# A change to a kernel

A Trainium2 kernel in raw Bass. Each change is traced through the code before it is run; then its result is given, and at the end why.

## The inputs

From the reference program:

~~~python
kernel_name = 'mk_macaron_d4_jaxref_r8_d9d932'
~~~

The reference program's inputs, by name, type and shape:

~~~text
L0_attn_x: float32 [4, 512, 128]
L0_attn_qkv_w: float32 [384, 128]
L0_attn_qkv_b: float32 [384]
L0_attn_proj_w: float32 [128, 128]
L0_attn_proj_b: float32 [128]
L0_attn_rel_pos_emb: float32 [255, 128]
L0_ffn_gate_w: float32 [8, 128]
L0_ffn_w1: float32 [8, 128, 512]
L0_ffn_b1: float32 [8, 512]
L0_ffn_w2: float32 [8, 512, 128]
L0_ffn_b2: float32 [8, 128]
L1_attn_Wq1: float32 [64, 128]
L1_attn_Wk1: float32 [64, 128]
L1_attn_Wq2: float32 [128, 128]
L1_attn_Wk2: float32 [128, 128]
L1_attn_Wv: float32 [128, 128]
L1_attn_Wo: float32 [128, 128]
L1_attn_bo: float32 [128]
L1_ffn_gate_weight: float32 [8, 128]
L1_ffn_w_gate: float32 [8, 64, 128]
L1_ffn_w_up: float32 [8, 64, 128]
L1_ffn_w_down: float32 [8, 128, 64]
L1_ffn_ws_gate: float32 [128, 128]
L1_ffn_ws_up: float32 [128, 128]
L1_ffn_ws_down: float32 [128, 128]
L2_attn_W_in: float32 [128, 256]
L2_attn_b_in: float32 [256]
L2_attn_W_out: float32 [128, 128]
L2_attn_b_out: float32 [128]
L2_ffn_w_gate: float32 [8, 128]
L2_ffn_w_in: float32 [8, 512, 128]
L2_ffn_w_out: float32 [8, 128, 512]
L3_attn_ln_gamma: float32 [128]
L3_attn_ln_beta: float32 [128]
L3_attn_W_qkv: float32 [384, 128]
L3_attn_b_qkv: float32 [384]
L3_attn_W_out: float32 [128, 128]
L3_attn_b_out: float32 [128]
L3_ffn_wg: float32 [128, 8]
L3_ffn_w1: float32 [8, 128, 512]
L3_ffn_b1: float32 [8, 512]
L3_ffn_w2: float32 [8, 512, 128]
L3_ffn_b2: float32 [8, 128]
~~~

## The kernel

This version passes the check below. Parts that the changes do not touch are left out, as marked.

~~~python
from contextlib import ExitStack
import concourse.bass as bass
from concourse import mybir
from concourse.bass import IndirectOffsetOnAxis
F32 = mybir.dt.float32
BF16 = mybir.dt.bfloat16
F16 = mybir.dt.float16
U32 = mybir.dt.uint32
ALU = mybir.AluOpType
ACT = mybir.ActivationFunctionType
AX = mybir.AxisListType.X
P = 128
B, T, D = 4, 512, 128
TOKENS = B * T
TILES = TOKENS // P
GROUP = T // P
E = 8
HID = 512
CH = HID // P
HEADS, HD = 16, 8
EPS = 1e-5
# ... lines 22 to 27 left out
    def sem(n):
        g.spent.append((name, g.nc.alloc_semaphore(f"{name}_{n}")))
        return g.spent[-1][1]
# ... lines 31 to 34 left out
    g.spent[:] = [(name, s) for name, s in g.spent if name in kept]
class LayerNormSems:
    def __init__(self, sem, twice=False, gate=None):
        self.stats, self.moments, self.var_eps = sem("ln_stats"), sem("ln_moments"), sem("ln_var_eps")
        self.rstd, self.xn = sem("ln_rstd"), sem("ln_rows")
        self.xnt_psum, self.xnt = sem("ln_rows_transposed"), sem("ln_columns")
        self.twice = twice
        self.gate = gate
# ... lines 43 to 50 stand in the diff
def ln_tile_stats(g, v, s, b, src=None):
    src = g.x if src is None else src
    for i in range(GROUP * b, GROUP * (b + 1)):
        g.nc.vector.bn_stats(g.stats[:, i, :], src[:, i, 0:D]).then_inc(s.stats, 1)
def ln_moments(g, v, s, b):
    nc = g.nc
    v.wait_ge(s.stats, GROUP * (b + 1))
    for i in range(GROUP * b, GROUP * (b + 1)):
        nc.vector.bn_aggr(g.moments[:, i, :], g.stats[:, i, :]).then_inc(s.moments, 1)
    v.wait_ge(s.moments, GROUP * (b + 1))
    nc.vector.tensor_scalar(g.var_eps[:, GROUP * b:GROUP * (b + 1)],
                            g.moments[:, GROUP * b:GROUP * (b + 1), 1],
                            EPS, None, ALU.add).then_inc(s.var_eps, 1)
def ln_rstd(g, pool, s, b):
    cols = slice(GROUP * b, GROUP * (b + 1))
    pool.wait_ge(s.var_eps, b + 1)
    g.nc.gpsimd.tensor_tensor(g.rstd[:, cols], g.var_eps[:, cols], g.neg_half[:, cols],
                              ALU.pow).then_inc(s.rstd, 1)
def ln_rows(g, v, s, b, src=None):
    src = g.x if src is None else src
    v.wait_ge(s.rstd, b + 1)
# ... lines 72 to 86 stand in the diff
        pe.wait_ge(s.xnt if s.gate is None else s.logits, b)
    for j in range(GROUP):
        mm = g.nc.tensor.transpose(bank[:, j * P:(j + 1) * P], g.xn[:, GROUP * b + j, 0:D], g.ident[:])
    mm.then_inc(s.xnt_psum, 1)
def ln_columns(g, act, s, b, bank):
    act.wait_ge(s.xnt_psum, b + 1)
    dst = g.xnt[:, b * T:(b + 1) * T]
    if s.twice:
        g.nc.scalar.activation(dst, bank[:], ACT.Identity, bias=g.gamma_beta[:, 1:2], scale=g.gamma_beta[:, 0:1]
                               ).then_inc(s.xnt, 1)
    else:
        g.nc.scalar.copy(dst, bank[:]).then_inc(s.xnt, 1)
# ... lines 99 to 104 left out
        mm = g.nc.tensor.matmul(bank[:, j * E:(j + 1) * E], g.xnt[:, i * P:(i + 1) * P], s.gate, start=True, stop=True)
# ... lines 106 to 112 left out
def ln_columns_and_logits(g, act, s, groups, banks):
    for b in groups:
        ln_columns(g, act, s, b, banks(b))
# ... lines 116 to 124 left out
def write_untaken(g, queue, mixtures):
    for n in mixtures:
        rows = g.dispatched[n]
        queue.dma_start(rows.rearrange("(p j) d -> p j d", p=P),
                        g.untaken[:, None, :].to_broadcast([P, rows.shape[0] // P, D + 1])).then_inc(g.untaken_written[n], 16)
def zero_returned(g, queue, half):
    rows = g.returned[half * TOKENS:(half + 1) * TOKENS, :]
    queue.dma_start(rows.rearrange("(p j) d -> p j d", p=P),
                    g.untaken[:, None, 0:D].to_broadcast([P, TILES, D])).then_inc(g.returned_zeroed, 16)
def setup(g, beside):
    nc = g.nc
    with ExitStack() as ctx:
        sem = semaphores(g, "setup")
        loaded = [sem(f"x_loaded{b}") for b in range(B)]
        small_loaded, made, ident_made, masked = sem("small_loaded"), sem("made"), sem("ident_made"), sem("masks")
        ln = LayerNormSems(sem, gate=g.gates[:, 0, :])
        block = ctx.enter_context(nc.Block(no_gpsimd_drain=True))
        @block.sync
        def _(sp):
# ... lines 144 to 146 left out
            for k, n in enumerate(("l0_gate", "l1_gate", "l2_gate", "l3_gate")):
# ... lines 148 to 162 left out
        def _(act):
# ... lines 164 to 167 left out
            nc.scalar.copy(g.xn[:, :, D], g.token[:, 0:TILES])
        @block.vector
        def _(v):
            nc.vector.memset(g.neg_half[:], -0.5)
# ... lines 172 to 177 left out
            for b in range(B):
                v.wait_ge(loaded[b], 16)
                ln_stats(g, v, ln, b)
                if b >= 1:
                    ln_rows(g, v, ln, b - 1)
# ... lines 183 to 185 left out
        def _(pool):
# ... lines 187 to 206 left out
            for part, unit in enumerate((RelativeBias.UNIT, 1.0)):
                for half in range(2):
                    rows = slice(HALF * half, HALF * half + HALF)
# ... lines 210 to 225 left out
def first_max_step(g, step, scores, best, work, onehot, tie):
    v, tiles = g.nc.vector, scores.shape[1]
# ... lines 228 to 237 left out
class Routing:
    CHOOSE, PLACE = 5, 7
    def __init__(self, g, ctx, name, n, choices, cap):
        sem = semaphores(g, name)
        sb = lambda n, shape, dt=F32: ctx.enter_context(g.nc.sbuf_tensor(f"{name}_{n}", shape, dt))
        self.g, self.choices, self.cap = g, choices, cap
        self.slots, self.dispatched, self.untaken_written = E * cap, g.dispatched[n], g.untaken_written[n]
        self.step, self.chosen, self.counted, self.taken, self.slots_ready, self.scattered = (sem(n) for n in (
            "routing_step", "chosen", "ranks_counted", "ranks_taken", "slots", "scattered"))
        self.steps = 0
        picks = choices * TILES
        self.best, self.tie = sb("best", [P, choices, TILES]), sb("expert_from_last", [P, choices, TILES])
        self.hot = sb("onehot", [P, choices, TILES, E], BF16)
        self.work, self.rest = sb("route_work", [P, GROUP, E]), sb("rest_logits", [P, GROUP, E])
        self.product = sb("rank_products", [P, TILES, E])
        self.base, self.rank, self.keep = sb("base", [P, picks]), sb("rank", [P, picks]), sb("keep", [P, picks])
        self.slot, self.scatter_i = sb("slot", [P, picks]), sb("scatter_i", [P, picks], U32)
# ... lines 255 to 278 left out
    def count(self, pe, b, bank):
# ... lines 280 to 284 left out
        for k in range(GROUP * (b + 1) - 1):
            t = max(0, k + 1 - GROUP * b)
            mm = nc.tensor.matmul(bank[:, t * E:GROUP * E], g.onesb[:],
                                  self.hot[:, 0, k:k + 1, :].to_broadcast([P, GROUP - t, E]),
                                  start=False, stop=k == GROUP * (b + 1) - 2)
        mm.then_inc(self.counted, 1)
    def count_second(self, pe, bank):
        g, nc = self.g, self.g.nc
        for k in range(TILES):
            if k % GROUP == 0:
                pe.wait_ge(self.chosen, 2 * (k // GROUP) + 1)
            nc.tensor.matmul(bank[:, 0:TILES * E], g.onesb[:], self.hot[:, 0, k:k + 1, :].to_broadcast([P, TILES, E]),
# ... lines 297 to 300 left out
        for k in range(TILES - 1):
            mm = nc.tensor.matmul(bank[:, (k + 1) * E:TILES * E], g.onesb[:],
                                  self.hot[:, 1, k:k + 1, :].to_broadcast([P, TILES - 1 - k, E]),
                                  start=False, stop=k == TILES - 2)
        mm.then_inc(self.counted, 1)
    def place_step(self, v, step, c, first, tiles, bank):
        ops = self.g.nc.vector
        nth = (first + tiles) // GROUP + c
        mine, here = slice(c * TILES + first, c * TILES + first + tiles), slice(first, first + tiles)
        self.own_last(v)
        if step == 0:
            self.mark(ops.tensor_scalar(self.base[:, mine], self.tie[:, c, here], -float(self.cap),
                                        float(self.slots) - OUT_OF_BOUNDS, ALU.mult, ALU.add))
        elif step == 1:
            v.wait_ge(self.chosen, self.choices * ((first + tiles) // GROUP - 1) + c + 1)
            v.wait_ge(self.counted, nth)
            ops.tensor_tensor(self.product[:, 0:tiles, :], bank[:, 0:tiles * E].rearrange("p (k e) -> p k e", e=E),
                              self.hot[:, c, here, :], ALU.mult).then_inc(self.taken, 1)
        elif step == 2:
            v.wait_ge(self.taken, nth)
            self.mark(ops.tensor_reduce(self.rank[:, mine], self.product[:, 0:tiles, :], axis=AX, op=ALU.add))
        elif step == 3:
            self.mark(ops.tensor_scalar(self.keep[:, mine], self.rank[:, mine], float(self.cap), None, ALU.is_lt))
        elif step == 4:
            self.mark(ops.tensor_tensor(self.slot[:, mine], self.base[:, mine], self.rank[:, mine], ALU.add))
        elif step == 5:
            self.mark(ops.tensor_tensor(self.slot[:, mine], self.slot[:, mine], self.keep[:, mine], ALU.mult))
# ... lines 328 to 330 left out
    def place(self, v, c, first, tiles, bank):
        for step in range(self.PLACE):
            self.place_step(v, step, c, first, tiles, bank)
    def scatter(self, pool, c, first, tiles, rows):
        if c == 0 and first == 0:
            pool.wait_ge(self.untaken_written, 16)
        pool.wait_ge(self.slots_ready, (first + tiles) // GROUP + c)
        for k in range(first, first + tiles):
            at = c * TILES + k
            self.g.nc.gpsimd.indirect_dma_start(
                out=self.dispatched[0:self.slots, :],
                out_offset=IndirectOffsetOnAxis(ap=self.scatter_i[:, at:at + 1], axis=0),
                in_=rows[:, k, :], in_offset=None,
                bounds_check=self.slots - 1, oob_is_err=False).then_inc(self.scattered, 16)
def moe_capacity(g, name, routing, routed, w1, b1, w2, b2, last=False, twice=False, gate=None, beside=None, prefetch=None,
# ... lines 346 to 349 left out
    sizes = [P] * full + [rest] * (rest > 0)
    nt = len(sizes)
    picks = choices * TILES
    tile_loads = 1 + (rest > 0)
    with ExitStack() as ctx:
        sem = semaphores(g, name)
        sb = lambda n, shape, dt=F32: ctx.enter_context(nc.sbuf_tensor(f"{name}_{n}", shape, dt))
        ln = None if last else LayerNormSems(sem, twice, gate)
# ... lines 358 to 362 left out
        h_psum, h_ready = sem("hidden_psum"), sem("hidden")
        o_psum, o_ready = sem("out_psum"), sem("out_rows")
        stored = [sem("stored0"), sem("stored1")]
        numbered, numbers_ready, added = sem("rows_numbered"), sem("slot_tokens"), sem("added")
        x_stored = sem("x_stored") if last else None
        returned = [sem(f"rows_returned{b}") for b in range(B)]
        xn2 = sb("second_rows", [P, TILES, D + 1]) if choices == 2 else None
        b1_sb = sb("b1", [P, E * CH])
        b2_sb = sb("b2", [P, E, D])
        w1_sb = [sb(f"w1_{i}", [P, HID]) for i in range(2)]
        w2_sb = [sb(f"w2_{i}", [P, CH, D]) for i in range(2)]
        d_sb = [sb(f"slots_{i}", [P, nt, D + 1]) for i in range(2)]
        dt_sb = [sb(f"slot_columns_{i}", [P, cap]) for i in range(2)]
        h_sb = [sb(f"hidden_{i}", [P, CH, cap]) for i in range(2)]
        o_sb = [sb(f"out_{i}", [P, nt, D]) for i in range(2)]
        slot_token = [sb(f"slot_tokens_{i}", [P, nt], U32) for i in range(2)]
        logits = g.logits
        best, keep = routing.best, routing.keep
        expd = sb("expd", [P, TILES, E])
        gates = sb("gates", [P, choices, TILES])
# ... lines 383 to 393 stand in the diff
            if prefetch:
                prefetch.load(sp)
            sp.dma_start(b1_sb[:], b1).then_inc(small_loaded, 16)
            sp.dma_start(b2_sb[:], b2.rearrange("e d -> (e d)").partition_broadcast(P)).then_inc(small_loaded, 16)
            def load_weights(e, i):
                sp.dma_start(w1_sb[i][:], w1[bass.ds(e * P, P), :]).then_inc(w_loaded[i], 16)
                sp.dma_start(w2_sb[i][:], w2[bass.ds(e * HID, HID), :].rearrange("(c p) d -> p c d", p=P)
# ... lines 401 to 413 left out
            with sp.Fori(0, E // 2 - 1) as k:
                for i in range(2):
# ... lines 416 to 418 left out
                    sp.wait_ge(o_psum, 2 * k + i + 1)
                    load_weights(2 * k + i + 2, i)
            for i in range(2):
                sp.wait_ge(stored[i], 16 * nt * (E // 2))
# ... lines 423 to 428 left out
            if last:
# ... lines 430 to 435 left out
        def _(pe):
# ... lines 437 to 441 left out
            def turn_slots(e, i, nth):
                pe.wait_ge(d_loaded[i], 16 * tile_loads * nth)
                for t, n in enumerate(sizes):
                    mm = nc.tensor.transpose(xnt_bank[i][:, t * P:t * P + n], d_sb[i][0:n, t, 0:D], g.ident[0:n, 0:n])
                mm.then_inc(dt_psum, 1)
            def hidden(e, i, nth):
                pe.wait_ge(dt_ready, e + 1)
                pe.wait_ge(w_loaded[i], 32 * nth)
                for c in range(CH):
# ... lines 451 to 463 stand in the diff
                    hidden(2 * k + i, i, k + 1)
                    turn_slots(2 * k + i + 1, 1 - i, k + 1 + i)
                    pe.wait_ge(o_ready, 2 * k + i + 1)
                    output(2 * k + i, i)
            for e in (E - 2, E - 1):
                hidden(e, e % 2, E // 2)
# ... lines 470 to 478 stand in the diff
        @block.scalar
        def _(act):
            if beside:
                beside.load_tiles(act)
            if products:
                products.load(act)
            if choices == 2:
                nc.scalar.copy(xn2[:, :, 0:D], g.xn[:, :, 0:D])
# ... lines 487 to 494 left out
            def hidden(e, i):
                for c in range(CH):
                    act.wait_ge(h_psum, CH * e + c + 1)
                    nc.scalar.activation(h_sb[i][:, c, :], h_bank[c][:, 0:cap], ACT.Relu,
                                         bias=b1_sb[:, bass.ds(e * CH + c, 1)]).then_inc(h_ready, 1)
            copy_columns(0, 0)
            with act.Fori(0, E // 2 - 1) as k:
                for i in range(2):
                    hidden(2 * k + i, i)
                    copy_columns(2 * k + i + 1, 1 - i)
            hidden(E - 2, 0)
            copy_columns(E - 1, 1)
            hidden(E - 1, 1)
            if products:
# ... lines 509 to 515 stand in the diff
            n = [0]
            def after(ins):
                n[0] += 1
                ins.then_inc(route, 1)
                v.wait_ge(route, n[0])
            nc.vector.memset(g.spare[:], 0.0).then_inc(o_ready, 2)
            for b in to_route:
                routing.choose(v, 0, b)
# ... lines 524 to 528 left out
            if choices == 1:
                nc.vector.tensor_tensor(expd[:], logits[:], best[:, 0, :, None].to_broadcast([P, TILES, E]),
                                        ALU.subtract).then_inc(exp_in, 1)
# ... lines 532 to 534 left out
            else:
                nc.vector.tensor_tensor(expd[:, :, 0], best[:, 1, :], best[:, 0, :], ALU.subtract).then_inc(exp_in, 1)
# ... lines 537 to 539 left out
                after(nc.vector.tensor_tensor(gates[:, 1, :], expd[:, :, 0], gates[:, 0, :], ALU.mult))
            after(nc.vector.scalar_tensor_tensor(weight[:], gates[:].rearrange("p k t -> p (k t)"), 0.5, keep[:],
                                                 ALU.mult, ALU.mult))
            v.wait_ge(small_loaded, 32)
            for e in range(E):
                i, nth = e % 2, e // 2 + 1
                if e >= 2:
                    v.wait_ge(stored[i], 16 * nt * (nth - 1))
                v.wait_ge(d_loaded[i], 16 * tile_loads * nth)
# ... lines 549 to 554 stand in the diff
                                            b2_sb[0:rest, e, :], ALU.add)
                nc.vector.tensor_tensor(o_sb[i][:, 0:full, :], o_bank[i][:, 0:full * D].rearrange("p (t d) -> p t d", d=D),
                                        b2_sb[:, e:e + 1, :].to_broadcast([P, full, D]), ALU.add).then_inc(o_ready, 1)
            def add_rows(b):
                v.wait_ge(returned[b], 16 * choices)
                for c in range(choices):
                    if c:
                        v.wait_ge(added, (choices * b + c) * GROUP)
                    for j in range(GROUP * b, GROUP * (b + 1)):
# ... lines 564 to 582 stand in the diff
                routing.scatter(pool, 0, GROUP * b, GROUP, g.xn)
            if choices == 2:
                pool.wait_ge(numbered, 1)
# ... lines 586 to 604 stand in the diff
    wide = chunks * P
    with ExitStack() as ctx:
        sem = semaphores(g, name)
        sb = lambda n, shape, dt=F32: ctx.enter_context(nc.sbuf_tensor(f"{name}_{n}", shape, dt))
        ln = LayerNormSems(sem, gate=gate)
        loaded = sem("weights_loaded")
        scores_done, route = sem("scores_done"), sem("route")
        weights_ready, turned, columns_ready = sem("combine_ready"), sem("combine_turned"), sem("combine_columns")
        g_psum, u_psum, cb_psum, y_psum = sem("gate_psum"), sem("up_psum"), sem("combine_psum"), sem("y_psum")
        silu_done, gated, hidden, summed = sem("silu_done"), sem("gated"), sem("hidden"), sem("summed")
# ... lines 615 to 643 left out
        def _(pe):
            pe.wait_ge(loaded, 48)
            def down(b):
                pe.wait_ge(hidden, chunks * (b + 1))
                if b >= 1:
                    pe.wait_ge(summed, b)
# ... lines 650 to 674 left out
            for k, (b, c) in enumerate(units):
# ... lines 676 to 718 left out
        def _(v):
# ... lines 720 to 740 left out
            nc.vector.tensor_tensor(part(2), combine[:], part(1), ALU.subtract).then_inc(weights_ready, 1)
            def add(b):
                v.wait_ge(y_psum, b + 1)
                rows = g.x[:, GROUP * b:GROUP * (b + 1), :].rearrange("p t d -> p (t d)")
                nc.vector.scalar_tensor_tensor(rows, y_bank[:], 0.5, rows, ALU.mult, ALU.add).then_inc(summed, 1)
                v.wait_ge(summed, b + 1)
            m = 0
            for k, (b, c) in enumerate(units):
# ... lines 749 to 753 left out
                if c < routed:
                    if k >= 2:
                        v.wait_ge(hidden, k - 1)
                    nc.vector.tensor_tensor(prod[:, k % 2, :], silu[:, k % 2, :], u_bank[k % 2][:],
                                            ALU.mult).then_inc(gated, 1)
# ... lines 759 to 761 left out
                    nc.vector.tensor_tensor(dst, prod[:, k % 2, :], cb_bank[:], ALU.mult).then_inc(hidden, 1)
                else:
                    nc.vector.tensor_tensor(dst, silu[:, k % 2, :], u_bank[k % 2][:], ALU.mult).then_inc(hidden, 1)
# ... lines 765 to 778 left out
class ExpertProducts:
    def __init__(self, g, ctx, name, products):
        sem = semaphores(g, name)
        self.g, self.products = g, products
        self.loaded = [sem(f"loaded{i}") for i in range(2)]
        self.product, self.copied = sem("product"), sem("copied")
        self.w_in = ctx.enter_context(g.nc.sbuf_tensor(f"{name}_in", [P, 2, 4 * CH, D], F32))
        self.w_out = ctx.enter_context(g.nc.sbuf_tensor(f"{name}_out", [P, 2, 4 * CH, D], F32))
    def load(self, act):
        a = self.g.a
        for i in range(2):
            rows = slice(i * 4 * HID, (i + 1) * 4 * HID)
            for dst, src in ((self.w_in, a["l2_w_in"]), (self.w_out, a["l2_w_out"])):
                act.dma_start(dst[:, i, :, :], src[rows, :].rearrange("(c p) d -> p c d", p=P)).then_inc(self.loaded[i], 16)
# ... lines 793 to 804 left out
def ffn2(g, name, products, gate=None, prefetch=None):
    nc, a = g.nc, g.a
    with ExitStack() as ctx:
        sem = semaphores(g, name)
        sb = lambda n, shape, dt=F32: ctx.enter_context(nc.sbuf_tensor(f"{name}_{n}", shape, dt))
        ln = LayerNormSems(sem, gate=gate)
        route, partial = sem("route"), sem("partial_sums")
        exp_in, exp_out, y_psum, weighted = sem("exp_in"), sem("exp_out"), sem("y_psum"), sem("weights")
        scaled, halved, summed, added = sem("scaled"), sem("halved"), sem("scaled_summed"), sem("added")
# ... lines 814 to 859 left out
        def _(act):
# ... lines 861 to 866 left out
            for b in range(B):
                if b >= 2:
                    act.wait_ge(added, b - 1)
                for n, u in enumerate(by_act):
                    act.wait_ge(y_psum, len(order) * b + order.index(u) + 1)
                    bank = y_bank[(len(order) * b + order.index(u)) % Y]
                    for e in range(GROUP):
                        nc.scalar.activation(shares[:, b % 2, n, e, :], bank[:, e * D:(e + 1) * D], ACT.Identity,
                                             scale=weight[:, GROUP * b + u[0], u[1] * GROUP + e:u[1] * GROUP + e + 1]
# ... lines 876 to 881 left out
        def _(v):
# ... lines 883 to 890 left out
            nc.vector.tensor_tensor(delta[:], best[:, 1, :], best[:, 0, :], ALU.subtract).then_inc(exp_in, 1)
# ... lines 892 to 900 left out
            sums, last = 0, {}
            def add_unit(turn, e, b):
                nonlocal sums
                for u in turn:
# ... lines 905 to 908 left out
                    if i in last:
                        v.wait_ge(partial, last[i])
                    nc.vector.scalar_tensor_tensor(g.x[:, i, :], y_bank[k % Y][:, e * D:(e + 1) * D],
                                                   weight[:, i, half * GROUP + e:half * GROUP + e + 1], g.x[:, i, :],
                                                   ALU.mult, ALU.add).then_inc(partial, 1)
                    sums += 1
                    last[i] = sums
            def add_shares(b):
                v.wait_ge(summed, b + 1)
                v.wait_ge(partial, (b + 1) * (sum(len(turn) for turn in by_dve) * GROUP))
                tiles = slice(GROUP * b, GROUP * b + len(by_act))
                nc.vector.tensor_tensor(g.x[:, tiles, :], g.x[:, tiles, :], shares[:, b % 2, :, 0, :], ALU.add).then_inc(added, 1)
# ... lines 921 to 933 left out
        def _(pool):
            for b in range(B):
# ... lines 936 to 939 left out
                nc.gpsimd.tensor_tensor(share(0, 1), share(0, 1), share(1, 2), ALU.add).then_inc(summed, 1)
                ln_rstd(g, pool, ln, b)
class RecurrenceWeights:
    def __init__(self, g, ctx):
        sb = lambda n, shape: ctx.enter_context(g.nc.sbuf_tensor(f"rec2_{n}", shape, F32))
        self.g, self.loaded = g, semaphores(g, "rec2")("weights_loaded")
        self.win, self.wout = sb("win", [P, 2 * D]), sb("wout", [P, D])
        self.bin, self.bout = sb("bin", [P, 2]), sb("bout", [P, D])
    def load(self, sp):
        a = self.g.a
        for dst, src in ((self.win, a["l2_win"]), (self.wout, a["l2_wout"]), (self.bin, a["l2_bin"]),
                         (self.bout, a["l2_bout"].partition_broadcast(P))):
            sp.dma_start(dst[:], src).then_inc(self.loaded, 16)
def recurrence2(g, name, weights, gate):
    nc, a = g.nc, g.a
    with ExitStack() as ctx:
        sem = semaphores(g, name)
        sb = lambda n, shape, dt=F32: ctx.enter_context(nc.sbuf_tensor(f"{name}_{n}", shape, dt))
        ln = LayerNormSems(sem, gate=gate)
# ... lines 959 to 999 left out
        def _(act):
            for b in range(B):
# ... lines 1002 to 1006 left out
                nc.scalar.activation(sh[:, b % 2, :], hid_bank[b % 2][:], ACT.Sigmoid, bias=bin_sb[:, 1:2]).then_inc(sig, 1)
# ... lines 1008 to 1016 left out
        def _(v):
# ... lines 1018 to 1022 left out
            def add(b):
                v.wait_ge(y_psum, b + 1)
                rows = g.x[:, GROUP * b:GROUP * (b + 1), :]
# ... lines 1026 to 1028 left out
                nc.vector.tensor_tensor(rows, rows, out[:].rearrange("p (t d) -> p t d", d=D), ALU.add).then_inc(added, 1)
# ... lines 1030 to 1032 left out
            for b in range(B):
# ... lines 1034 to 1036 left out
                nc.vector.scalar_tensor_tensor(drive[:, b % 2, :], silu[:, b % 2, :], 0.1, sg[:, b % 2, :],
                                               ALU.mult, ALU.mult).then_inc(used, 1)
# ... lines 1039 to 1041 left out
                nc.vector.tensor_tensor_scan(states[:, b % 2, :], decay[:], drive[:, b % 2, :], 0.0,
                                             ALU.mult, ALU.add).then_inc(scanned, 1)
# ... lines 1044 to 1062 left out
HALF = 64
# ... lines 1064 to 1066 left out
KR = R1 * R2
# ... lines 1068 to 1072 left out
class RelativeBias:
# ... lines 1074 to 1077 left out
    def __init__(self, g, ctx, name, kq, qk, flips):
        sem = semaphores(g, name)
        sb = lambda n, shape, dt=F32: ctx.enter_context(g.nc.sbuf_tensor(f"{name}_{n}", shape, dt))
        self.g, self.kq, self.qk, self.flips = g, kq, qk, flips
        self.loaded, self.summed, self.less_last, self.split, self.lines_filled = (sem(n) for n in (
            "loaded", "summed", "less_last", "split", "lines_filled"))
        self.turned, self.lined, self.stored, self.tiled = (sem(n) for n in (
            "turned", "lined", "lines_stored", "tiled"))
        self.tables = sb("tables", [P, 3, P])
        self.sums = sb("sums", [P, 3, HEADS])
        self.rest = sb("rest", [P, HEADS])
        self.parts = sb("parts", [P, 3, HEADS], F16)
        self.line = sb("line", [self.ROWS, self.L], F16)
        self.identh = sb("identh", [P, P], F16)
    def load(self, sp):
        a = self.g.a
        for k, src in enumerate((a["l0_rel"], a["l0_rel_back"], a["l0_rel"][P - 1, :].partition_broadcast(P))):
            sp.dma_start(self.tables[:, k, :], src).then_inc(self.loaded, 16)
# ... lines 1096 to 1101 left out
    def sum_heads(self, v):
        nc, parts = self.g.nc, self.parts
        v.wait_ge(self.loaded, 48)
        nc.vector.tensor_reduce(self.sums[:].rearrange("p k h -> p (k h)"),
                                self.tables[:].rearrange("p k (h d) -> p (k h) d", d=HD), axis=AX, op=ALU.add
                                ).then_inc(self.summed, 1)
        v.wait_ge(self.summed, 1)
        nc.vector.tensor_tensor(self.sums[:, 0:2, :], self.sums[:, 0:2, :],
                                self.sums[:, 2:3, :].to_broadcast([P, 2, HEADS]), ALU.subtract).then_inc(self.less_last, 1)
        v.wait_ge(self.less_last, 1)
        nc.vector.tensor_scalar(parts[:, self.HI:self.BACK + 1:self.BACK - self.HI, :], self.sums[:, 0:2, :],
                                1.0 / self.UNIT, None, ALU.mult).then_inc(self.split, 1)
        v.wait_ge(self.split, 1)
        nc.vector.scalar_tensor_tensor(self.rest[:], parts[:, self.HI, :], -self.UNIT, self.sums[:, 0, :],
                                       ALU.mult, ALU.add).then_inc(self.split, 1)
# ... lines 1117 to 1129 left out
    def load_tiles(self, act):
        act.wait_ge(self.stored, 16)
        lines = self.g.bias_lines.tensor
        for half in range(2):
            rows = slice(HALF * half, HALF * half + HALF)
# ... lines 1135 to 1142 left out
class AttentionWeights:
    def __init__(self, g, ctx, kind):
        sb = lambda n, shape: ctx.enter_context(g.nc.sbuf_tensor(f"att{kind}_{n}", shape, F32))
        self.g, self.layer, self.projected_apart = g, f"l{kind}", kind != 1
        self.loaded = semaphores(g, f"att{kind}")("weights_loaded")
        self.wo, self.bo = sb("wo", [P, D]), sb("bo", [P, D])
        if self.projected_apart:
            self.wq, self.wk, self.wv = sb("wq", [P, P]), sb("wk", [P, P]), sb("wv", [P, P])
            self.bq, self.bk, self.bv = sb("bq", [P, 1]), sb("bk", [P, 1]), sb("bv", [P, D])
            self.loads = 16 * 8
        else:
            self.wqk = sb("wqk", [P, T])
            self.loads = 16 * 3
    def load(self, sp):
# ... lines 1157 to 1162 left out
        for dst, src in pairs + [(self.wo, part("wo")), (self.bo, part("bo").partition_broadcast(P))]:
            sp.dma_start(dst[:], src).then_inc(self.loaded, 16)
def attention(g, name, kind, weights, gate, bias=None, routing=None):
# ... lines 1166 to 1168 left out
    scale = HD ** -0.5 if split else KR ** -0.5
# ... lines 1170 to 1184 left out
    with ExitStack() as ctx:
        sem = semaphores(g, name)
        sb = lambda n, shape, dt=F32: ctx.enter_context(nc.sbuf_tensor(f"{name}_{n}", shape, dt))
        if kind == 0:
            bias_kq, bias_qk, flips = bias
        ln = LayerNormSems(sem, gate=gate)
# ... lines 1191 to 1201 left out
        o_psum, o_copied, t_psum, t_norm = sem("context_psum"), sem("context"), sem("context_turned"), sem("context_rows")
# ... lines 1203 to 1222 left out
        else:
            wqk = weights.wqk
            pj = sb("pj", [P, 2, GROUP, T])
            outer = sb("outer", [P, 2, 2, GROUP, P])
# ... lines 1227 to 1234 left out
        o_bank, misc_bank = g.bank[6], g.bank[7]
# ... lines 1236 to 1252 left out
        def _(sp):
            def write_side(b, side, rows, done):
                dst = g.terms[b % 2][side]
                times = ((0, 0, 3), (3, 1, 2), (5, 2, 1)) if side == 0 else ((0, 0, 3), (3, 0, 2), (5, 0, 1))
                for at, part, n in times:
                    if side == 0:
                        src = parts[rows, 0, part:part + 1, :].to_broadcast([rows.stop - rows.start, n, T])
                    else:
                        src = parts[rows, 1, 0:n, :]
                    sp.dma_start(dst[at:at + n, rows, :].rearrange("j r t -> r j t"), src).then_inc(done, 16)
# ... lines 1263 to 1335 left out
        def _(pe):
# ... lines 1337 to 1361 left out
            def rows_bias(G, p, u):
                k, c0, pair = G * X + p * U + u, 0, PAIRS * (G % GROUPS) + p
                for t in row_units[u]:
# ... lines 1365 to 1374 left out
                    else:
                        for r in range(2):
                            mm = nc.tensor.matmul(dst(r), g.identb[:], g.mask_qk[:], start=False, stop=True,
                                                  skip_group_check=True)
# ... lines 1379 to 1400 left out
            def columns_bias(G, p, u):
                c0, pair = 0, PAIRS * (G % GROUPS) + p
                for s in units[u]:
                    w, last = min(2 * P, width[s]), s == units[u][-1]
                    for n in range(BIAS_PARTS):
                        for chunk in range(2):
                            for r in range(2):
                                half, end = slice(HALF * r, HALF * r + HALF), last and n == BIAS_PARTS - 1 and chunk == 1
                                mm = nc.tensor.matmul(g.psum[:, cols_bank + r, c0:c0 + w], flips[half, n, chunk, :],
                                                      bias_kq[half, pair, chunk, n, 0:w], start=False, stop=end,
                                                      skip_group_check=True)
# ... lines 1412 to 1421 left out
            def context_step(G, s):
# ... lines 1423 to 1433 left out
                if s == GROUP - 1:
                    mm.then_inc(o_psum, 1)
# ... lines 1436 to 1573 left out
        def _(act):
            def exponentials(G, x):
                p, u = divmod(x, U)
                w = sum(width[s] for s in units[u])
                for r in range(2):
                    act.wait_ge(cols_psum, 2 * (G * X + x) + r + 1)
                    if G >= 2 and x == 0 and r == 0:
                        act.wait_ge(o_psum, G - 1)
# ... lines 1582 to 1600 left out
            def take_qk(b, side):
# ... lines 1602 to 1604 left out
                nc.scalar.activation(rest[:, side, :], misc_bank[:], ACT.Identity, bias=(bq_scaled, bk)[side][:, 0:1],
                                     scale=(scale, 1.0)[side]).then_inc(taken, 1)
# ... lines 1607 to 1838 left out
        def _(pool):
# ... lines 1840 to 1868 left out
            def add_bias(b):
                rows = g.x[:, GROUP * b:GROUP * (b + 1), :]
# ... lines 1871 to 1918 left out
class Shared:
    def __init__(self, nc, a, out):
        sb = lambda n, shape, dt=F32: nc.alloc_sbuf_tensor(n, shape, dt)
        self.nc = nc
        self.a, self.out = a, out
        self.spent = []
        self.x = sb("x_rows", [P, TILES, D])
        self.xn = sb("normalised_rows", [P, TILES, D + 1])
        self.xnt = sb("normalised_columns", [P, TOKENS])
        self.gates = sb("gates", [P, 4, E])
        self.logits = sb("logits", [P, TILES, E])
        self.gamma_beta = sb("gamma_beta", [P, 2])
        self.untaken = sb("untaken", [P, D + 1])
        self.token_i = sb("token_numbers_i", [P, 2 * TILES], U32)
        self.token = sb("token_numbers", [P, 2 * TILES])
        self.expert_selector = sb("expert_selector", [P, E // 2, P], BF16)
        self.stats = sb("stats", [P, TILES, 6])
        self.moments = sb("moments", [P, TILES, 2])
        self.var_eps = sb("var_eps", [P, TILES])
        self.rstd = sb("rstd", [P, TILES])
        self.neg_half = sb("neg_half", [P, TILES])
        self.ident = sb("ident", [P, P])
        self.identb = sb("identb", [P, P], BF16)
        self.onesb = sb("onesb", [P, P], BF16)
        self.beforeb = sb("beforeb", [P, P], BF16)
        self.mask_kq = sb("mask_kq", [P, P], BF16)
        self.mask_qk = sb("mask_qk", [P, P], BF16)
        self.rev = sb("rev", [P, TILES, E])
        self.tie = sb("tie", [P, TILES])
        self.spare = sb("spare", [P, 1])
        self.psum = nc.alloc_psum_tensor("psum", [P, 8, T], F32)
        self.bank = [self.psum[:, i, :] for i in range(8)]
        self.terms = [[nc.dram_tensor(f"score_terms{i}_{side}", (TERMS, P, T), BF16).ap() for side in range(2)]
                      for i in range(2)]
        self.bias_lines = nc.dram_tensor("bias_lines", (RelativeBias.ROWS, RelativeBias.L), F16).ap()
        self.dispatched = [nc.dram_tensor(f"dispatched{n}", (slots, D + 1), F32).ap()
                           for n, slots in enumerate((E * CAP0, E * CAP0, E * CAP3, E * CAP3))]
        self.returned = nc.dram_tensor("returned", (2 * TOKENS, D), F32).ap()
        self.untaken_written = [nc.alloc_semaphore(f"untaken_written{n}") for n in range(4)]
        self.returned_zeroed = nc.alloc_semaphore("returned_zeroed")
def program(nc, a, out, wanted=range(12)):
# ... lines 1960 to 1964 left out
    with nc.sbuf_tensor("products2", [P, 2, 4 * D], F32) as products:
        with ExitStack() as routes:
            first, second = route(routes, 0, "route0_0", 1, CAP0), route(routes, 1, "route0_1", 1, CAP0)
            with ExitStack() as ctx:
                weights = AttentionWeights(g, ctx, 0)
                bias_kq = ctx.enter_context(nc.sbuf_tensor("bias_kq", [P, HEADS // 2, 2, BIAS_PARTS, 2 * P], F16))
                bias_qk = ctx.enter_context(nc.sbuf_tensor("bias_qk", [P, HEADS // 2, 2, 2 * P], F16))
                flips = ctx.enter_context(nc.sbuf_tensor("flips", [P, 2, 2, P], F16))
                with ExitStack() as beside:
                    bias = RelativeBias(g, beside, "bias", bias_kq, bias_qk, flips)
# ... lines 1975 to 2015 left out
    for layer, w, bias, wo, bo in (("l0", "L0_attn_qkv_w", "L0_attn_qkv_b", "L0_attn_proj_w", "L0_attn_proj_b"),
                                   ("l3", "L3_attn_W_qkv", "L3_attn_b_qkv", "L3_attn_W_out", "L3_attn_b_out")):
# ... lines 2018 to 2050 left out
~~~

## The check

Each version is built for the chip and then run in the instruction-level simulator with its race detector on. The run must end, and the outputs must be finite and agree with the reference within bounds. A version can fail by a data race, a semaphore race, a deadlock, NaN or inf, wrong values, a read of memory that it has not written, or a refusal by the build. The simulator fills memory that was never written with NaN and refuses most reads of bytes that still belong to an earlier tile.

## Change 1, to the kernel above

~~~diff
--- before.py
+++ after.py
@@ -43,8 +43,7 @@
         if gate is not None:
             self.logits_psum, self.logits = sem("ln_logits_psum"), sem("ln_logits")
         if twice:
-            self.outer = LayerNormSems(lambda n: sem("outer_" + n))
-            self.summed = sem("ln_summed")
+            self.inner_var, self.affine = sem("ln_inner_var"), sem("ln_affine")
 def ln_stats(g, v, s, b, src=None):
     ln_tile_stats(g, v, s, b, src)
     ln_moments(g, v, s, b)
@@ -72,15 +71,43 @@
     for i in range(GROUP * b, GROUP * (b + 1)):
         g.nc.vector.tensor_scalar(g.xn[:, i, 0:D], src[:, i, 0:D], g.moments[:, i, 0:1],
                                   g.rstd[:, i:i + 1], ALU.subtract, ALU.mult).then_inc(s.xn, 1)
-def ln_outer(g, v, s, b):
-    ln_rows(g, v, s.outer, b)
-    v.wait_ge(s.outer.xn, GROUP * (b + 1))
-    tiles = slice(GROUP * b, GROUP * (b + 1))
-    g.nc.vector.tensor_tensor(g.x[:, tiles, :], g.x[:, tiles, :], g.xn[:, tiles, 0:D], ALU.add).then_inc(s.summed, 1)
-    ln_stats(g, v, s, b, src=g.xn)
-def ln_inner(g, v, s, b):
-    v.wait_ge(s.summed, b + 1)
-    ln_rows(g, v, s, b, src=g.xn)
+class TwofoldNorm:
+    def __init__(self, g, sb, s):
+        self.g, self.s = g, s
+        self.var, self.rstd = sb("ln_var_pair", [P, 2, TILES]), sb("ln_rstd_pair", [P, 2, TILES])
+        self.factor, self.shift = sb("ln_factor", [P, TILES]), sb("ln_shift", [P, TILES])
+    def stats(self, v, b):
+        g, nc, s, cols = self.g, self.g.nc, self.s, slice(GROUP * b, GROUP * (b + 1))
+        ln_tile_stats(g, v, s, b)
+        v.wait_ge(s.stats, GROUP * (b + 1))
+        for i in range(GROUP * b, GROUP * (b + 1)):
+            nc.vector.bn_aggr(g.moments[:, i, :], g.stats[:, i, :]).then_inc(s.moments, 1)
+        v.wait_ge(s.moments, GROUP * (b + 1))
+        nc.vector.tensor_scalar(self.var[:, 0, cols], g.moments[:, cols, 1], EPS, None, ALU.add).then_inc(s.var_eps, 1)
+        nc.vector.tensor_scalar(self.var[:, 1, cols], g.moments[:, cols, 1], 1.0 + EPS, EPS * EPS, ALU.mult, ALU.add
+                                ).then_inc(s.inner_var, 1)
+    def roots(self, pool, b):
+        g, s, cols = self.g, self.s, slice(GROUP * b, GROUP * (b + 1))
+        pool.wait_ge(s.var_eps, b + 1)
+        pool.wait_ge(s.inner_var, b + 1)
+        g.nc.gpsimd.tensor_tensor(self.rstd[:, :, cols], self.var[:, :, cols],
+                                  g.neg_half[:, None, cols].to_broadcast([P, 2, GROUP]), ALU.pow).then_inc(s.rstd, 1)
+    def rows(self, v, b):
+        g, nc, s, cols = self.g, self.g.nc, self.s, slice(GROUP * b, GROUP * (b + 1))
+        v.wait_ge(s.rstd, b + 1)
+        for i in range(GROUP * b, GROUP * (b + 1)):
+            nc.vector.tensor_scalar(g.xn[:, i, 0:D], g.x[:, i, :], g.moments[:, i, 0:1], self.rstd[:, 1, i:i + 1],
+                                    ALU.subtract, ALU.mult).then_inc(s.xn, 1)
+        nc.vector.tensor_scalar(self.factor[:, cols], self.rstd[:, 0, cols], 1.0, None, ALU.add).then_inc(s.affine, 1)
+        nc.vector.scalar_tensor_tensor(self.shift[:, cols], g.moments[:, cols, 0], -1.0, self.rstd[:, 0, cols],
+                                       ALU.mult, ALU.mult).then_inc(s.affine, 1)
+    def residual(self, act, b):
+        g, s = self.g, self.s
+        act.wait_ge(s.xn, GROUP * (b + 1))
+        act.wait_ge(s.affine, 2 * (b + 1))
+        for i in range(GROUP * b, GROUP * (b + 1)):
+            g.nc.scalar.activation(g.x[:, i, :], g.x[:, i, :], ACT.Identity, bias=self.shift[:, i:i + 1],
+                                   scale=self.factor[:, i:i + 1])
 def ln_transpose(g, pe, s, b, bank, one_bank=False):
     pe.wait_ge(s.xn, GROUP * (b + 1))
     if one_bank and b >= 1:
@@ -383,11 +410,13 @@
         denom = sb("denom", [P, TILES])
         weight = sb("weight", [P, picks])
         back = sb("back", [P, picks, D])
+        twofold = TwofoldNorm(g, sb, ln) if twice else None
         xnt_bank = [g.bank[0], g.bank[1]]
         rank_bank = g.bank[2:7]
         to_route = range(routed, B)
         h_bank = g.bank[2:6]
         o_bank = g.bank[6:8]
+        last_bank = [g.bank[7], g.bank[6], g.bank[0], g.bank[1]]
         block = ctx.enter_context(nc.Block(no_gpsimd_drain=True))
         @block.sync
         def _(sp):
@@ -451,13 +480,23 @@
                     nc.tensor.matmul(h_bank[c][:, 0:cap], w1_sb[i][:, c * P:(c + 1) * P], dt_sb[i][:],
                                      start=True, stop=True).then_inc(h_psum, 1)
             def output(e, i):
+                for c in range(CH):
+                    pe.wait_ge(h_ready, CH * e + c + 1)
+                    for t, n in enumerate(sizes):
+                        mm = nc.tensor.matmul(o_bank[i][0:n, t * D:(t + 1) * D],
+                                              h_sb[i][:, c, t * P:t * P + n], w2_sb[i][:, c, :],
+                                              start=(c == 0 and t == 0), stop=(c == CH - 1), skip_group_check=True)
+                mm.then_inc(o_psum, 1)
+            def last_output(e, i):
                 pe.wait_ge(h_ready, CH * (e + 1))
                 for t, n in enumerate(sizes):
+                    if t == 1:
+                        pe.wait_ge(o_ready, e + 2)
                     for c in range(CH):
-                        mm = nc.tensor.matmul(o_bank[i][0:n, t * D:(t + 1) * D],
+                        mm = nc.tensor.matmul(last_bank[t][0:n, 0:D],
                                               h_sb[i][:, c, t * P:t * P + n], w2_sb[i][:, c, :],
                                               start=(c == 0), stop=(c == CH - 1))
-                mm.then_inc(o_psum, 1)
+                    mm.then_inc(o_psum, 1)
             turn_slots(0, 0, 1)
             with pe.Fori(0, E // 2 - 1) as k:
                 for i in range(2):
@@ -470,9 +509,10 @@
                 if e == E - 2:
                     turn_slots(E - 1, 1, E // 2)
                 pe.wait_ge(o_ready, e + 1)
-                output(e, e % 2)
+                (output if e == E - 2 else last_output)(e, e % 2)
             if products:
                 pe.wait_ge(dt_ready, E)
+                pe.wait_ge(o_ready, E + 1 + nt)
                 products.multiply(pe, xnt_bank)
             if not last:
                 ln_transpose_and_logits(g, pe, ln, range(B), lambda b: g.bank[2 + b])
@@ -509,7 +549,11 @@
                 products.copy(act, xnt_bank)
             if beside:
                 act.wait_ge(beside.tiled, 16 * 4 * (BIAS_PARTS + 1))
-            if not last:
+            if twice:
+                for b in range(B):
+                    ln_columns(g, act, ln, b, g.bank[2 + b])
+                    twofold.residual(act, b)
+            elif not last:
                 ln_columns_and_logits(g, act, ln, range(B), lambda b: g.bank[2 + b])
         @block.vector
         def _(v):
@@ -549,6 +593,12 @@
                 if rest:
                     nc.vector.tensor_copy(slot_token[i][0:rest, full:nt], d_sb[i][0:rest, full:nt, D])
                 nc.vector.tensor_copy(slot_token[i][:, 0:full], d_sb[i][:, 0:full, D]).then_inc(numbers_ready, 1)
+                if e == E - 1:
+                    for t, m in enumerate(sizes):
+                        v.wait_ge(o_psum, e + t + 1)
+                        nc.vector.tensor_tensor(o_sb[i][0:m, t, :], last_bank[t][0:m, 0:D], b2_sb[0:m, e, :],
+                                                ALU.add).then_inc(o_ready, 1)
+                    continue
                 v.wait_ge(o_psum, e + 1)
                 if rest:
                     nc.vector.tensor_tensor(o_sb[i][0:rest, full, :], o_bank[i][0:rest, full * D:(full + 1) * D],
@@ -564,19 +614,20 @@
                         k = c * TILES + j
                         nc.vector.scalar_tensor_tensor(g.x[:, j, :], back[:, k, :], weight[:, k:k + 1],
                                                        g.x[:, j, :], ALU.mult, ALU.add).then_inc(added, 1)
-            for b in range(B + 2):
+            for b in range(B + 1):
                 if b < B:
                     add_rows(b)
                     if not last:
                         v.wait_ge(added, choices * GROUP * (b + 1))
-                        ln_stats(g, v, ln.outer if twice else ln, b)
-                if twice:
-                    if 0 <= b - 1 < B:
-                        ln_outer(g, v, ln, b - 1)
-                    if 0 <= b - 2 < B:
-                        ln_inner(g, v, ln, b - 2)
-                elif not last and 0 <= b - 1 < B:
-                    ln_rows(g, v, ln, b - 1)
+                        if twice:
+                            twofold.stats(v, b)
+                        else:
+                            ln_stats(g, v, ln, b)
+                if not last and 0 <= b - 1 < B:
+                    if twice:
+                        twofold.rows(v, b - 1)
+                    else:
+                        ln_rows(g, v, ln, b - 1)
         @block.gpsimd
         def _(pool):
             for b in to_route:
@@ -586,19 +637,19 @@
                 routing.scatter(pool, 1, 0, TILES, xn2)
             pool.wait_ge(g.returned_zeroed, 16 * choices)
             for e in range(E):
-                pool.wait_ge(o_ready, e + 3)
                 for t, m in enumerate(sizes):
+                    pool.wait_ge(o_ready, e + 3 + (t if e == E - 1 else 0))
                     nc.gpsimd.indirect_dma_start(
                         out=g.returned[0:choices * TOKENS, :],
                         out_offset=IndirectOffsetOnAxis(ap=slot_token[e % 2][0:m, t:t + 1], axis=0),
                         in_=o_sb[e % 2][0:m, t, :], in_offset=None,
                         bounds_check=choices * TOKENS - 1, oob_is_err=False).then_inc(stored[e % 2], 16)
             if not last:
-                for b in range(B + 1):
-                    if b < B:
-                        ln_rstd(g, pool, ln.outer if twice else ln, b)
-                    if twice and b >= 1:
-                        ln_rstd(g, pool, ln, b - 1)
+                for b in range(B):
+                    if twice:
+                        twofold.roots(pool, b)
+                    else:
+                        ln_rstd(g, pool, ln, b)
 def ffn1(g, name, gate=None, prefetch=None, fill=()):
     nc, a = g.nc, g.a
     routed, chunks = 4, 5
~~~

### Trace

1. The hunks, in order:
   - `LayerNormSems`: the nested `outer` set and `summed` go; `inner_var` and `affine` come.
   - `ln_outer`/`ln_inner` become `TwofoldNorm`, with four small SBUF tensors and writes to `g.xn`, `g.x`.
   - `moe_capacity`: `twofold` and `last_bank` (banks 7, 6, 0, 1).
   - PE: `output` swaps its loops; `last_output` handles expert 7, with a bank and an `o_psum` increment per tile.
   - PE: an extra `o_ready` wait before `products.multiply`.
   - ACT: a `twice` branch with `residual`.
   - DVE: a per-tile ending for expert 7; the LayerNorm loop runs B+1 trips.
   - Pool: the `o_ready` wait moves into the tile loop; one root per group.

2. Arithmetic. Let v be the variance of a row. The first norm gives variance v/(v+eps), so the second root is of v/(v+eps)+eps. The product of both roots is ((v+eps)·(v/(v+eps)+eps))^-0.5 = (v(1+eps)+eps²)^-0.5. The code has `1.0 + EPS, EPS * EPS, ALU.mult, ALU.add`, which matches. The mean after the first norm is 0, so `(x - mean) * rstd[1]` is the double norm. The removed residual was x + (x−m)·r0. The new one is x·(1+r0) + (−m·r0), and `factor`, `shift` hold exactly those. Values agree to rounding.

3. Who writes the new tensors before they are read? `var[:, 0, cols]` and `var[:, 1, cols]` are written after `v.wait_ge(s.moments, GROUP * (b + 1))`. Pool waits for `var_eps` b+1 and `inner_var` b+1, then writes both rows of `rstd`. `neg_half` is filled in setup. All Pool operands are SBUF, and `ALU.pow` is already used there by `ln_rstd`. `rows` waits for `rstd` b+1. For b=0 the counts are stats 4, moments 4, var_eps 1, inner_var 1, rstd 1, xn 4, affine 2; for b=3 they are 16, 16, 4, 4, 4, 16, 8. Every wait asks for exactly these. Each semaphore has one incrementing engine.

4. Does ACT's in-place write of `g.x` race with DVE? `rows(b)` reads `g.x[:, i, :]` and increments `s.xn`; ACT waits for `GROUP * (b + 1)`, so those reads are complete. `bn_stats` of the group is earlier still, its completion waited for through `stats`. `add_rows(b+1)` touches other tiles, and `added` was waited for before `stats(b)`. ACT reads `shift` and `factor` after `affine` 2(b+1). The last writes of `g.x` carry no increment. The reader is in a later Block; setup likewise ends with `nc.scalar.copy(g.xn[:, :, D], ...)` without one, and scatters read that in a later Block. That boundary's ordering is in the builder, but this line shows the handover relied upon.

5. Does the `twice` ACT branch lose the logits? `ln_columns_and_logits` is replaced by `ln_columns` alone. If a `twice` call carried a gate, `s.logits` would not be incremented. The call lines are left out. The double norm with `gamma_beta` looks like an attention input, and a gate belongs to a norm in front of a routed layer; without a gate only `ln_columns` is needed. No printed line pairs the two. PE transposes group b into `bank[2 + b]` after `s.xn`, so ACT's order columns, residual, columns forms no cycle.

6. Regular `output`. For e=0: at c=0, t=0, `start` is true and covers `sizes[0]`, 128 partitions, so the whole bank's bits clear. For t≥1 at c=0 the bits are clear and the matmul overwrites its own 128 columns; c=1..3 accumulate. This is the idiom the Trainium skill's PSUM page describes: `first_mm` only on the first matmul in the bank, with groups in disjoint columns. A partial last tile sets bits only in its own columns. `skip_group_check=True` is given.

7. Are the finer waits sufficient? `h_ready` at `CH * e + c + 1` is met after ACT wrote `h_sb[i][:, c, :]`. The last c still waits for CH(e+1), so the next `hidden` does not overwrite an `h_bank` that ACT still reads. ACT meanwhile reads banks 2..5 and PE writes 6 or 7, so banks differ. `o_psum` rises on the final matmul, and the tensor engine page states that matmuls complete in program order, so the SP reload of weights stays covered.

8. Banks in `last_output`, e=7, i=1. `o_ready` starts at 2 and is e+3 after expert e. PE waits for 8: expert 5 finished, so bank 7 is free. Bank 6 holds expert 6; `t == 1` waits for e+2 = 9, which is expert 6's increment. DVE's earlier partial-tile read of bank 6 precedes that increment on its strict FIFO. Bank 0 was last read by ACT's columns of expert 6, bank 1 by those of expert 7; `hidden(7)` waited for `dt_ready` 8. Four banks cover nt up to 4, the number of 128-column tiles one old output bank could hold. Each uses its own `start`.

9. Counts at the end. `o_psum` is 7 after expert 6, then 8+t; DVE waits for `e + t + 1` = 8+t. `o_ready` becomes 10+t; Pool waits for 7+3+t. The total is 9+nt, and `products` waits for `E + 1 + nt` = 9+nt, so DVE has finished banks 0 and 1 before they are rewritten. SP's printed `o_psum` waits stop at 6. `stored` still gets nt increments per expert. `continue` skips only the old ending of the last trip.

10. Does Pool see finished data? The first `o_ready` of expert 7 follows the `slot_token` copies on DVE, as its single increment did before. Tile t of `o_sb` is disjoint from the tiles DVE still writes, and reuse was gated by `stored`. PE's 9 needs expert 6 from DVE, which needs `o_psum` 7, already issued: no cycle.

11. Later PE work in banks 2..5 follows `s.xn`, after DVE's output reads. `g.xn` is rewritten at the same stage as before, after rows have returned. Space grows by 384 bytes a partition, and the semaphore count drops.

12. Forecast: nothing printed breaks. The riskiest new access is the last expert's tile 1 in bank 6, closed by `pe.wait_ge(o_ready, e + 2)`. The remaining doubt is the unseen gate of the `twice` calls and the Block boundary after `residual`. A pass is expected.

Verdict before the run: it passes the check (chance of passing: 87 in 100).

### Result

The version passed the check. It also gave the right result on a Trainium2 chip.

## Why change 1 passed

A near version failed with a data race:

~~~text
PsumBankConflict: PSUM bank conflict (core 0): DVE READ(psum) and the earlier PE WRITE(psum) both use PSUM bank 7, partitions 0-31, and nothing orders them: the earlier instruction is PE instruction #221 and engine DVE is only synchronized with PE instructions through #217.
Prior Instruction I-620 :  PE Matmult out=[dt.float32@psum_set+3712:[[4096, 128], [1, 128]]] in=[dt.float32@moe0_0_w2_1_set+384:[[512, 128], [1, 128]], dt.float32@moe0_0_hidden_1_set+1088:[[1280, 128], [1, 128]]] start_tensor_calc=False stop_tensor_calc=True tile_size=(128, 128) tile_position=(0, 0)  update:S[moe0_0_out_psum]++1
[cut]
~~~

From that version to this one:

~~~diff
--- before.py
+++ after.py
@@ -417,4 +417,5 @@
         h_bank = g.bank[2:6]
         o_bank = g.bank[6:8]
+        last_bank = [g.bank[7], g.bank[6], g.bank[0], g.bank[1]]
         block = ctx.enter_context(nc.Block(no_gpsimd_drain=True))
         @block.sync
@@ -490,6 +491,8 @@
                 pe.wait_ge(h_ready, CH * (e + 1))
                 for t, n in enumerate(sizes):
+                    if t == 1:
+                        pe.wait_ge(o_ready, e + 2)
                     for c in range(CH):
-                        mm = nc.tensor.matmul(o_bank[i][0:n, t * D:(t + 1) * D],
+                        mm = nc.tensor.matmul(last_bank[t][0:n, 0:D],
                                               h_sb[i][:, c, t * P:t * P + n], w2_sb[i][:, c, :],
                                               start=(c == 0), stop=(c == CH - 1))
@@ -510,4 +513,5 @@
             if products:
                 pe.wait_ge(dt_ready, E)
+                pe.wait_ge(o_ready, E + 1 + nt)
                 products.multiply(pe, xnt_bank)
             if not last:
@@ -593,5 +597,5 @@
                     for t, m in enumerate(sizes):
                         v.wait_ge(o_psum, e + t + 1)
-                        nc.vector.tensor_tensor(o_sb[i][0:m, t, :], o_bank[i][0:m, t * D:(t + 1) * D], b2_sb[0:m, e, :],
+                        nc.vector.tensor_tensor(o_sb[i][0:m, t, :], last_bank[t][0:m, 0:D], b2_sb[0:m, e, :],
                                                 ALU.add).then_inc(o_ready, 1)
                     continue
~~~

The likeliest break is the last expert. `last_output` raises `o_psum` after each tile, so DVE can read tile 0 while PE still writes tile 1. `last_bank = [g.bank[7], g.bank[6], g.bank[0], g.bank[1]]` sends each tile to its own bank, and DVE reads `last_bank[t]`.

The near version kept all tiles in `o_bank[i]`, which is bank 7 for i=1. Its message shows PE writing `psum_set+3712`, which is 7·512+128: bank 7, tile 1. The operand offsets 384 and 1088 fit c=3, t=1 with a capacity of 320. DVE was synchronized through #217 and the write is #221, four matmuls later, one tile of CH=4. The DVE read is therefore likely tile 0's. The columns are disjoint, but the message's rule is bank and partitions. The Trainium skill's PSUM page agrees: two engines in one bank and quadrant collide even at disjoint columns.

Moving to bank 6 brings a new hazard: expert 6's rows may still be read there. `pe.wait_ge(o_ready, e + 2)` before tile 1 asks for 9, which is reached only after expert 6's last DVE add (2+7). Bank 0 was last read by ACT for expert 6's columns and bank 1 for expert 7's; `pe.wait_ge(dt_ready, e + 1)` covers both. In `output`, one increment after all matmuls keeps DVE out until PE has finished the bank.

The trace in hindsight. Step 8 decided it: bank 7 is free at `o_ready` 8, bank 6 at 9, and banks 0 and 1 after `dt_ready` 8. Step 9's counts also recount correctly: 8+t for `o_psum`, 10+t for `o_ready`.

One reason is missing. No step says that DVE reading tile t while PE writes tile t+1 would collide in a shared bank; step 8 only asks whether each bank is free of its earlier user. The near run shows that the separate banks are the main protection.

Step 5 rested on left-out call lines for the gate, and step 4 on unseen Block ordering after `residual`. The simulator pass shows that neither fails the check, and the separate chip run gave the right result.

To carry over. When one completion increment per expert becomes one per tile, check that the tile being read and the tile still being written lie in different PSUM banks, and that each newly borrowed bank waits for its previous reader.
